# A change to a kernel

A Trainium2 kernel in raw Bass. Each change is traced through the code before it is run; then its result is given, and at the end why.

## The inputs

From the reference program:

~~~python
kernel_name = 'mk_gnn_preln_d1_gnn_r8_d8cb73'
_drawn_inputs = setup_inputs
def setup_inputs(seed: int=0):
    np.random.seed(seed)
    _w = jnp.asarray
    def _rec_inputs():
        import jax
        import jax.numpy as jnp
        _gk = jax.random.key(seed)
        x = -0.0001006 + 1 * jax.random.normal(jax.random.fold_in(_gk, 1), (12500, 48), jnp.float32)
        src = jax.random.randint(jax.random.fold_in(_gk, 2), (400000,), 0, 12500, jnp.int32)
        dst = jnp.minimum((12500 * jax.random.uniform(jax.random.fold_in(_gk, 3), (400000,)) ** 2.0).astype(jnp.int32), 99999)
        _o = jnp.argsort(dst, stable=True)
        src = src[_o]
        dst = dst[_o]
        edge_attr_32 = 0.000189758 + 1.00013 * jax.random.normal(jax.random.fold_in(_gk, 11), (400000, 32), jnp.float32)
        return (x, src, dst, edge_attr_32)
    x, src, dst, edge_attr_32 = _rec_inputs()
    def _L0_gnn_setup():
        import jax, jax.numpy as jnp
        import numpy as np
        N_NODES = 12500
        key = jax.random.key(seed)
        k1, k2, k3, k4, k5, k6 = jax.random.split(key, 6)
        node_dim, edge_dim, hidden = (48, 32, 128)
        E = 200000
        x = jax.random.normal(k1, (N_NODES, node_dim), dtype=jnp.float32)
        edge_index = jax.random.randint(k2, (2, E), 0, N_NODES, dtype=jnp.int64)
        edge_attr = jax.random.normal(k3, (E, edge_dim), dtype=jnp.float32)
        in_dim = 2 * node_dim + edge_dim
        s1 = 1.0 / np.sqrt(in_dim)
        s2 = 1.0 / np.sqrt(hidden)
        W1 = jax.random.uniform(k4, (in_dim, hidden), minval=-s1, maxval=s1, dtype=jnp.float32)
        b1 = jax.random.uniform(k5, (hidden,), minval=-s1, maxval=s1, dtype=jnp.float32)
        W2 = jax.random.uniform(k6, (hidden, node_dim), minval=-s2, maxval=s2, dtype=jnp.float32)
        b2 = jnp.zeros((node_dim,), dtype=jnp.float32)
        return {'x': x, 'edge_index': edge_index, 'edge_attr': edge_attr, 'W1': W1, 'b1': b1, 'W2': W2, 'b2': b2}
    _L0_gnn_all = _L0_gnn_setup()
    _L0_gnn_in = {k: v for k, v in _L0_gnn_all.items() if k in ('W1', 'b1', 'W2', 'b2')}
    del _L0_gnn_all
    return {'x': x, 'src': src, 'dst': dst, 'edge_attr_32': edge_attr_32, 'L0_gnn_W1': _L0_gnn_in['W1'], 'L0_gnn_b1': _L0_gnn_in['b1'], 'L0_gnn_W2': _L0_gnn_in['W2'], 'L0_gnn_b2': _L0_gnn_in['b2']}
def setup_inputs(seed=0):
    import zlib
    import numpy as np
    out = dict(_drawn_inputs(seed))
    spreads = {'L0_gnn_b2': (0.0, 0.1)}
    factors = {}
    for name, (base, spread) in spreads.items():
        noise = np.random.default_rng([zlib.crc32(name.encode()), seed]).standard_normal(out[name].shape)
        drawn = base * np.exp(spread * noise) if base else spread * noise
        out[name] = jnp.asarray(drawn.astype(out[name].dtype))
    for name, factor in factors.items():
        out[name] = (out[name] * factor).astype(out[name].dtype)
    return out
~~~

## The kernel

This version passes the check below. Parts that the changes do not touch are left out, as marked.

~~~python
from contextlib import ExitStack
import concourse.bass as bass
from concourse import mybir
F32 = mybir.dt.float32
I32 = mybir.dt.int32
F32R = mybir.dt.float32r
ALU = mybir.AluOpType
ACT = mybir.ActivationFunctionType
AX = mybir.AxisListType
ds = bass.ds
P = 128
BANK = 512
TILES = 4
SLOTS = 4
WIN = 48
# ... lines 16 to 18 left out
BLOCKS = 9
# ... lines 20 to 27 left out
EARLY = 16
EARLY_A = 32
EARLY_B = 8
# ... lines 31 to 43 left out
def gnn(nc, x_rows, x_main, x_last, x_t, src_t, src_p, dst_t, dst_n, edge_t, w1, b1, w2, b2, out_t):
    feat, n_nodes = x_t.shape
# ... lines 46 to 55 left out
    early_tiles = EARLY * TILES
    p_cols = items * e_cols // P
    span = BLOCKS * P
# ... lines 59 to 65 left out
    chunk_tiles, units = 14, 7
    chunks = node_tiles // chunk_tiles
    e_row = 64
    k_rows = e_row + edge_feat
    h_rows = 2 * feat + 1
    late = 16
    late_groups = late + 2
    front = n_nodes * 95 // 100
    pieces = 5
    front_piece = front // pieces
    gen_cols, gen_k = 500, 5
    rounds = n_nodes // (gen_cols * gen_k)
    assert hidden == P and 0 < last < P and feat == WIN and k_rows <= P
    assert chunks * chunk_tiles == node_tiles and chunk_tiles == 2 * units
    assert n_tiles == ALL_TILES and cycles > EARLY + 5
    assert BLOCKS * PARTS >= node_tiles and RUN_PARTS[0] * words <= BANK and runs == PERIOD
    assert PERIOD == 2 * SLOTS and LEAD == SLOTS and early_tiles == EARLY_A + EARLY_B + EARLY_C
    assert rounds * gen_cols * gen_k == n_nodes and front_piece * pieces == front
    a_table = nc.dram_tensor("a_table", [padded, hidden], F32).ap()
    b_table = nc.dram_tensor("b_table", [padded, hidden], F32).ap()
    dst_row = nc.dram_tensor("dst_row", [P, n_tiles], F32).ap()
    key_row = nc.dram_tensor("key_row", [P, p_cols], F32).ap()
    base_row = nc.dram_tensor("base_row", [1, groups], F32).ap()
    ctx = ExitStack()
    with ctx:
        def sb(name, shape, dt=F32):
            return ctx.enter_context(nc.sbuf_tensor(name, shape, dt))
        def sem(name):
            return ctx.enter_context(nc.semaphore(name))
        nodes = sb("nodes", [P, padded])
        src_sb = sb("src_sb", [P, n_tiles], I32)
        dst_sb = sb("dst_sb", [P, n_tiles], I32)
        dst_rel = sb("dst_rel", [P, n_tiles])
        gath = sb("gath", [P, SLOTS, TILES, hidden])
        lhs = sb("lhs", [k_rows, SLOTS, e_cols])
        rhs = sb("rhs", [k_rows, SLOTS, hidden])
        onehot = sb("onehot", [P, SLOTS, TILES, WIN])
        deg = sb("deg", [WIN, SLOTS])
        b2_deg = sb("b2_deg", [e_row + WIN, 2, feat])
        pair_ident = sb("pair_ident", [e_row + WIN, 2 * WIN])
        sums = sb("sums", [P, 2 * WIN])
        sums_p = sb("sums_p", [P, WIN])
        idx = sb("idx", [P, SLOTS, TILES], I32)
# ... lines 109 to 115 stand in the diff
        rhs_p = sb("rhs_p", [P, hidden])
        p_b2_deg = sb("p_b2_deg", [P, feat])
        p_deg = sb("p_deg", [P, 1])
        key_sb = sb("key_sb", [P, 3, p_cols])
# ... lines 120 to 126 stand in the diff
        w_ab = sb("w_ab", [h_rows, 2, 2, hidden], F32R)
        w2_sb = sb("w2_sb", [hidden, feat])
        b2_bc = sb("b2_bc", [P, feat])
        ident = sb("ident", [P, P])
        ones_col = sb("ones_col", [P, 1])
        iota_gen = sb("iota_gen", [P, gen_cols])
        iota_part = sb("iota_part", [P, 1])
        base_f = sb("base_f", [1, groups])
        base_i = sb("base_i", [1, groups], I32)
        covered = sb("covered", [P, 1])
        counted = sb("counted", [P, COUNT_PIECES])
        flag = sb("flag", [1, 1], I32)
        late_min = sb("late_min", [1, 2])
        settled = sb("settled", [1, 1], I32)
        gen_idx = sb("gen_idx", [P, 2], I32)
        gen_dst = sb("gen_dst", [P, 2])
        gen_rel = sb("gen_rel", [P, gen_k])
        gen_off = sb("gen_off", [P, gen_k])
        gen_msg = sb("gen_msg", [P, feat])
        out_sb = nodes[0:feat, 0:n_nodes]
        half_stage = chunk_tiles * 2 * hidden
        ab_stage = nodes[:, 0:2 * half_stage].rearrange("p (b j t h) -> p b j t h", b=2, j=chunk_tiles, t=2)
        win_at = 2 * half_stage
        dst_bc = nodes[e_row:e_row + WIN, win_at:win_at + SLOTS * e_cols].rearrange("p (s c) -> p s c", s=SLOTS)
        first_node = nodes[e_row:e_row + WIN, win_at + SLOTS * e_cols:win_at + SLOTS * e_cols + groups]
        bc_at = win_at + SLOTS * e_cols + groups
        base_bc = nodes[:, bc_at:bc_at + groups]
        early_at = bc_at + groups
        early_a = nodes[:, early_at:early_at + EARLY_A * feat].rearrange("p (t f) -> p t f", f=feat)
        gath_cols = gath[:].rearrange("p s t h -> p (s t h)")
        early_b = gath_cols[:, SLOTS * e_cols - EARLY_B * feat:SLOTS * e_cols].rearrange("p (t f) -> p t f", f=feat)
        assert EARLY_B * feat <= e_cols
        pack_low = (key_sb[:, 0:2, :].rearrange("p a c -> p (a c)")[:, 0:chunk_tiles * whole],
                    onehot[:].rearrange("p s t w -> p (s t w)")[:, 0:chunk_tiles * whole])
        spread_i = sq_sb[:].rearrange("p t f -> p (t f)")[:, 0:chunk_tiles * whole].rearrange(
            "p (j w) -> p j w", w=whole).bitcast(I32)
        h_pair = p_hot_sb[:].rearrange("p (b j f) -> p b j f", b=2, j=chunk_tiles)
        early_h = dst_sb[:, 0:early_tiles * feat].bitcast(F32).rearrange("p (t f) -> p t f", f=feat)
        early_parts = ((early_b, 0, EARLY_B), (early_a[:, 0:16, :], EARLY_B, 16), (early_a[:, 16:32, :], EARLY_B + 16, 16),
                       (early_c[:, 0:12, :], EARLY_B + EARLY_A, 12), (early_c[:, 12:24, :], EARLY_B + EARLY_A + 12, 12))
        held = EARLY_B + EARLY_A + 12
        p_dst_bc = nodes[e_row:e_row + WIN, 0:e_cols]
        dst_nat = dst_rel[:]
        gen_oh = h_tab[:].rearrange("p q f -> p (q f)")[:, 0:gen_k * gen_cols].rearrange("p (k c) -> p k c", k=gen_k)
        x_sb = work[:].rearrange("p (j f) -> p j f", f=feat)
        x_sb_i = x_sb.bitcast(I32)
        at = 0
        def part(cols):
            nonlocal at
            at += cols
            assert at <= node_tiles * feat
            return work[:, at - cols:at]
        p_hot = p_hot_sb[:, 0:2 * BLOCKS * P].rearrange("p (b i e) -> p b i e", b=2, i=BLOCKS)
        p_key = part(e_cols)
        assert e_cols <= chunk_tiles * feat
        p_sel = part(2 * PARTS * words).rearrange("p (b w j) -> p b w j", b=2, j=PARTS)
        p_words = part(TILES * words).rearrange("p (t w) -> p t w", t=TILES)
        p_words_i = p_words.bitcast(I32)
        p_low = part(TILES * whole).rearrange("p (t w) -> p t w", t=TILES).bitcast(I32)
        p_bits = part(TILES * whole).rearrange("p (t w) -> p t w", t=TILES).bitcast(I32)
        p_h_i = p_h[:].bitcast(I32)
        p_above = part((PARTS + 1) * TILES).rearrange("p (j t) -> p j t", t=TILES)
        p_mask = part(PARTS * TILES).rearrange("p (j t) -> p j t", t=TILES)
        p_lhs = part(e_cols)
        p_r = part(e_cols).rearrange("p (t h) -> p t h", t=TILES)
        p_onehot = part(TILES * WIN).rearrange("p (t w) -> p t w", t=TILES)
        inside = sq_sb[:].rearrange("p t f -> p (t f)").rearrange("p (b c) -> p b c", b=2)
        gen_z = gath[:, 0, 0, :]
        gen_b = gath[:, 1, 0, :]
        gen_a = gath[:, 2, 0, :]
        gen_zt = gath[:, 3, 0, :]
        ps = ctx.enter_context(nc.psum_tensor("ps", [P, 8, BANK], F32))
        ps_ab = ps[:, 0:4, :].rearrange("p s (j w) -> p s j w", j=2)
        ps_ht = ps[0:2 * feat, 4:6, 0:2 * P]
        ps_z = ps[:, 0:2, :]
        ps_sum = ps[:, 2, 0:2 * WIN]
        ps_out = ps[0:feat, 3, 0:2 * WIN]
        ps_sum_p = ps[:, 2, 2 * WIN:3 * WIN]
        ps_out_p = ps[0:feat, 3, 2 * WIN:3 * WIN]
        ps_cov = ps[0:1, 4, 0:1]
        ps_run = ps[:, 4:6, 0:RUN_PARTS[0] * words]
# ... lines 208 to 213 stand in the diff
        x_tail, xt_in, pads_zero = sem("x_tail"), sem("xt_in"), sem("pads_zero")
        w_in, we_in, w2_in = sem("w_in"), sem("we_in"), sem("w2_in")
        dst_in, dst_nat_in, src_in = sem("dst_in"), sem("dst_nat_in"), sem("src_in")
        dst_float, dst_row_stored = sem("dst_float"), sem("dst_row_stored")
        tail_zero, ident_zero, ident_ready = sem("tail_zero"), sem("ident_zero"), sem("ident_ready")
        ones_ready, iota_ready, iota_copied = sem("ones_ready"), sem("iota_ready"), sem("iota_copied")
        base_step, base_ready, base_stored, base_spread = sem("base_step"), sem("base_ready"), sem("base_stored"), sem("base_spread")
        rel_ready, pair_zero, pair_ready = sem("rel_ready"), sem("pair_zero"), sem("pair_ready")
        first_ready, inside_step = sem("first_ready"), sem("inside_step")
        cov_summed, flag_ready = sem("cov_summed"), sem("flag_ready")
        settled_step, settled_ready = sem("settled_step"), sem("settled_ready")
        stat_step, var_ready, std_ready, rstd_ready = sem("stat_step"), sem("var_ready"), sem("std_ready"), sem("rstd_ready")
        h_ready, h_turned, ht_ready = sem("h_ready"), sem("h_turned"), sem("ht_ready")
        prod_ready, ab_ready = sem("prod_ready"), sem("ab_ready")
        b_stored = [[sem(f"b_stored{k}_{b}") for b in range(2)] for k in range(len(stores))]
        a_stored = [[sem(f"a_stored{k}_{b}") for b in range(2)] for k in range(len(stores))]
        idx_ready, hot_ready, hott_ready = sem("idx_ready"), sem("hot_ready"), sem("hott_ready")
        gathered = [sem(f"gathered{u}") for u in range(SLOTS)]
        loaded = [sem(f"loaded{u}") for u in range(SLOTS)]
        dst_loaded = [sem(f"dst_loaded{u}") for u in range(SLOTS)]
        z_ready, z_added, r_ready = sem("z_ready"), sem("z_added"), sem("r_ready")
        summed, sums_copied, b2_ready = sem("summed"), sem("sums_copied"), sem("b2_ready")
        folded, out_added = sem("folded"), sem("out_added")
        out_stored = sem("out_stored")
        g_idx_in, g_e_in, g_gathered = sem("g_idx_in"), sem("g_e_in"), sem("g_gathered")
        g_z, g_step, g_r, g_turned, g_rt = sem("g_z"), sem("g_step"), sem("g_r"), sem("g_turned"), sem("g_rt")
        g_prod, g_msg, g_hot, g_sum, g_acc = sem("g_prod"), sem("g_msg"), sem("g_hot"), sem("g_sum"), sem("g_acc")
        key_step, key_stored = sem("key_step"), sem("key_stored")
        hi_ready, lo_ready, wide_zero, w_hi_ready, w_lo_ready = sem("hi_ready"), sem("lo_ready"), sem("wide_zero"), sem("w_hi_ready"), sem("w_lo_ready")
        p_key_in, p_loaded, p_dst_in = sem("p_key_in"), sem("p_loaded"), sem("p_dst_in")
        p_hot_ready, p_run_done, p_above_ready, p_mask_ready = sem("p_hot_ready"), sem("p_run_done"), sem("p_above_ready"), sem("p_mask_ready")
        p_picked, p_h_ready, p_turned, p_lhs_ready = sem("p_picked"), sem("p_h_ready"), sem("p_turned"), sem("p_lhs_ready")
        p_dst_hot, p_dst_hot_t, p_z_ready, p_r_ready = sem("p_dst_hot"), sem("p_dst_hot_t"), sem("p_z_ready"), sem("p_r_ready")
        p_b2_ready, p_summed, p_copied = sem("p_b2_ready"), sem("p_summed"), sem("p_copied")
        p_folded, p_out_added = sem("p_folded"), sem("p_out_added")
        early_in, early_step, early_var = sem("early_in"), sem("early_step"), sem("early_var")
        early_rows = [sem(f"early_rows{q}") for q in range(5)]
        early_std, early_rstd, early_ready = sem("early_std"), sem("early_rstd"), sem("early_ready")
        early_kept = sem("early_kept")
        pack_step, packed, words_kept = sem("pack_step"), sem("packed"), sem("words_kept")
        ident_copied = sem("ident_copied")
        unpack_step, p_unpacked = sem("unpack_step"), sem("p_unpacked")
# ... lines 256 to 258 left out
        dst_flat = dst_row.rearrange("p t -> (p t)").unsqueeze(0)
        key_flat = key_row.rearrange("p t -> (p t)").unsqueeze(0)
# ... lines 261 to 270 left out
        def tile_of(k, it):
            if k < LEAD:
                return early_tiles + within(k)
            k -= LEAD
            c = min(k // PERIOD, cycles - 1)
            return early_tiles + LEAD_TILES + c * CYCLE_TILES + within(k - c * PERIOD) + it * CYCLE_TILES
        def p_tile(c, it):
            return early_tiles + LEAD_TILES + GATHER_TILES + (c + it) * CYCLE_TILES
        kinds = 8
        def by_kind(rows):
            a, b = early_tiles, early_tiles + LEAD_TILES
# ... lines 282 to 309 left out
        def _(sp):
            sp.dma_start(x_sb[:, 0:chunk_tiles, :], x_main[:, 0:chunk_tiles, :]).then_inc(x_first, 16)
            sp.dma_start(x_sb[:, chunk_tiles:2 * chunk_tiles, :], x_main[:, chunk_tiles:2 * chunk_tiles, :]
                         ).then_inc(x_second, 16)
            sp.dma_start(x_sb[:, 2 * chunk_tiles:full, :], x_main[:, 2 * chunk_tiles:full, :]).then_inc(x_rest, 16)
# ... lines 315 to 323 left out
            sp.dma_start(src_sb[:, early_tiles:n_tiles], src_t[:, early_tiles:n_tiles]).then_inc(src_in, 16)
# ... lines 325 to 345 left out
            for c in range(chunks):
# ... lines 347 to 354 left out
                for k, (u0, u1) in enumerate(stores):
                    sp.wait_ge(ab_ready, c * units + u1)
                    j0, j1 = c * chunk_tiles + 2 * u0, c * chunk_tiles + 2 * u1
# ... lines 358 to 377 left out
            def store_front(k):
                part = slice(k * front_piece, (k + 1) * front_piece)
# ... lines 380 to 384 left out
                with sp.If(front_settled > 0):
                    sp.dma_start(out_t[:, part], out_sb[:, part]).then_inc(out_stored, 16)
# ... lines 387 to 452 left out
            with sp.If(front_settled < 1):
                for k in range(pieces):
                    part = slice(k * front_piece, (k + 1) * front_piece)
                    sp.dma_start(out_t[:, part], out_sb[:, part]).then_inc(out_stored, 16)
# ... lines 457 to 460 left out
        def _(pool):
# ... lines 462 to 471 left out
            nc.gpsimd.iota(key_iota[:], [[P, BLOCKS]], base=0, channel_multiplier=1,
# ... lines 473 to 476 left out
            for q, (rows, first, count) in enumerate(early_parts):
                for t in range(count):
# ... lines 479 to 518 left out
        def _(act):
            def root(c):
                act.wait_ge(var_ready, c + 1)
                nc.scalar.activation(stat[:, 3, :], stat[:, 2, :], ACT.Sqrt).then_inc(std_ready, 1)
            def keep_hi(c):
# ... lines 524 to 526 left out
                nc.scalar.copy(h_pair[:, c % 2, :, 0:feat], x_sb[:, c * chunk_tiles:(c + 1) * chunk_tiles, :]).then_inc(hi_ready, 1)
            def keep_words(c):
                part = slice(c * chunk_tiles, (c + 1) * chunk_tiles)
                act.wait_ge(packed, c + 1)
                nc.scalar.copy(h_tab[:, part, 0:feat], x_sb[:, part, :])
                nc.scalar.copy(h_tab[:, part, feat:words], pack_low[c % 2].rearrange("p (j w) -> p j w", w=whole)
# ... lines 533 to 545 left out
            act.dma_start(src_sb[:, 0:early_tiles], src_t[:, 0:early_tiles]).then_inc(early_in, 16)
# ... lines 547 to 634 left out
            def cycle(c, it, first=False, final=False):
                for j in range(PERIOD + EXTRA if final else PERIOD):
# ... lines 637 to 658 left out
                    if first and j == 5:
                        act.wait_ge(early_var, 5)
                        nc.scalar.activation(early_stat[:, 3, held:early_tiles], early_stat[:, 2, held:early_tiles], ACT.Sqrt
                                             ).then_inc(early_std, 1)
                    if c == 1 and j == 5:
                        act.wait_ge(early_ready, 4)
                    if j == 5 and c < EARLY:
                        keep_early(c, it)
                    if j == 6 and not first:
                        rectify_tail(place_p(c - 1, it))
            keep_words(3)
            keep_words(4)
            act.wait_ge(early_var, 4)
            nc.scalar.activation(early_stat[:, 3, 0:held], early_stat[:, 2, 0:held], ACT.Sqrt).then_inc(early_std, 1)
            keep_words(5)
            keep_words(6)
            weigh_b2(0, 0)
            rectify(0, 0)
            act.wait_ge(early_ready, 2)
            act.dma_start(out_sb[:, bc_at:n_nodes], x_t[:, bc_at:n_nodes]).then_inc(xt_in, 16)
            cycle(0, 0, first=True)
            cycle(1, 0)
            with act.Fori(0, EARLY - 2) as it:
                cycle(2, it)
            cycle(EARLY, 0)
            cycle(EARLY + 1, 0)
            with act.Fori(0, cycles - 3 - EARLY) as it:
                cycle(EARLY + 2, it)
            cycle(cycles - 1, 0, final=True)
            for k in range(fetched, fetched + 3):
                weigh_b2(k - 3, 0)
                rectify(k - 3, 0)
                if k % 2 == 0:
                    copy_sums(k - 3, 0)
                if k == fetched:
                    copy_sums_tail(place_p(items - 1, 0))
            act.wait_ge(flag_ready, 1)
            outside = act.value_load(flag[0:1, 0:1], min_val=0, max_val=n_edges)
            with act.If(outside > 0):
                with act.Fori(0, true_tiles) as t:
                    act.wait_ge(g_step, 6 * t + 6)
                    nc.scalar.activation(gen_z, gen_z, ACT.Relu).then_inc(g_r, 1)
                    act.wait_ge(g_turned, t + 1)
                    nc.scalar.copy(gen_zt, ps[:, 1, 0:P]).then_inc(g_rt, 1)
            with act.Else():
                act.nop()
        @block.vector
        def _(dve):
            def stats(c, between=None, aside=None):
                xc = x_sb[:, c * chunk_tiles:(c + 1) * chunk_tiles, :]
                nc.vector.tensor_reduce(stat[:, 0, :], xc, AX.X, ALU.add).then_inc(stat_step, 1)
                if between is not None:
                    split_lo(between)
                dve.wait_ge(stat_step, 4 * c + 1)
                nc.vector.scalar_tensor_tensor(
                    xc, stat[:, 0, :].unsqueeze(2).to_broadcast([P, chunk_tiles, feat]), -1.0 / feat, xc,
                    ALU.mult, ALU.add).then_inc(stat_step, 1)
                dve.wait_ge(stat_step, 4 * c + 2)
                sq = sq_sb[:, 0:chunk_tiles, :]
                nc.vector.tensor_tensor(sq, xc, xc, ALU.mult).then_inc(stat_step, 1)
                dve.wait_ge(stat_step, 4 * c + 3)
                nc.vector.tensor_reduce(stat[:, 1, :], sq, AX.X, ALU.add).then_inc(stat_step, 1)
                dve.wait_ge(stat_step, 4 * c + 4)
                nc.vector.tensor_scalar(stat[:, 2, :], stat[:, 1, :], 1.0 / feat, EPS, ALU.mult, ALU.add
                                        ).then_inc(var_ready, 1)
                if aside is not None:
                    aside()
                dve.wait_ge(std_ready, c + 1)
                if c:
                    dve.wait_ge(h_ready, c)
                nc.vector.reciprocal(stat[:, 4, :], stat[:, 3, :]).then_inc(rstd_ready, 1)
            def write_h(c):
                dve.wait_ge(rstd_ready, c + 1)
                nc.vector.scalar_tensor_tensor(
                    x_sb[:, c * chunk_tiles:(c + 1) * chunk_tiles, :], x_sb[:, c * chunk_tiles:(c + 1) * chunk_tiles, :], 0.0,
                    stat[:, 4, :].unsqueeze(2).to_broadcast([P, chunk_tiles, feat]),
                    ALU.max, ALU.mult).then_inc(h_ready, 1)
            def split_lo(c):
                dve.wait_ge(hi_ready, c + 1)
                nc.vector.tensor_tensor(h_pair[:, c % 2, :, feat:2 * feat], x_sb[:, c * chunk_tiles:(c + 1) * chunk_tiles, :],
                                        h_pair[:, c % 2, :, 0:feat].bitcast(F32), ALU.subtract).then_inc(lo_ready, 1)
            def pack_words(c):
                h, low = x_sb_i[:, c * chunk_tiles:(c + 1) * chunk_tiles, :], (1 << LOW_BITS) - 1
                words_i = pack_low[c % 2].rearrange("p (j w) -> p j w", w=whole).bitcast(I32)
                done, n = 5 * c, feat - whole
                if c >= 2:
                    dve.wait_ge(words_kept, c - 1)
                if c:
                    dve.wait_ge(packed, c)
                dve.wait_ge(h_ready, c + 1)
                nc.vector.tensor_scalar(words_i, h[:, :, 0:whole], low, WORD_SHIFT, ALU.bitwise_and,
                                        ALU.logical_shift_left).then_inc(pack_step, 1)
                for q in range(2):
                    field = ((1 << SPLIT_BITS) - 1) << SPLIT_BITS * q
                    nc.vector.tensor_scalar(spread_i[:, :, n * q:n * (q + 1)], h[:, :, whole:feat], field,
                                            FIELD_SHIFT + 2 - SPLIT_BITS * q, ALU.bitwise_and, ALU.logical_shift_left
                                            ).then_inc(pack_step, 1)
                dve.wait_ge(pack_step, done + 3)
                nc.vector.tensor_scalar(spread_i, spread_i, 2, FIELD_MARK, ALU.arith_shift_right, ALU.bitwise_xor
                                        ).then_inc(pack_step, 1)
                dve.wait_ge(hi_ready, c + 1)
                dve.wait_ge(lo_ready, c + 1)
                nc.vector.tensor_scalar(h, h, -(1 << LOW_BITS), None, ALU.bitwise_and).then_inc(pack_step, 1)
                dve.wait_ge(pack_step, done + 5)
                nc.vector.tensor_tensor(words_i, spread_i, words_i, ALU.bitwise_or).then_inc(packed, 1)
            def early_stats(q):
                xc, first, count = early_parts[q]
                part = slice(first, first + count)
                sq = sq_sb[:, 0:count, :]
                dve.wait_ge(early_rows[q], 16 * count)
                nc.vector.tensor_reduce(early_stat[:, 0, part], xc, AX.X, ALU.add).then_inc(early_step, 1)
                dve.wait_ge(early_step, 4 * q + 1)
                nc.vector.scalar_tensor_tensor(
                    xc, early_stat[:, 0, part].unsqueeze(2).to_broadcast([P, count, feat]), -1.0 / feat, xc,
                    ALU.mult, ALU.add).then_inc(early_step, 1)
                dve.wait_ge(early_step, 4 * q + 2)
                nc.vector.tensor_tensor(sq, xc, xc, ALU.mult).then_inc(early_step, 1)
                dve.wait_ge(early_step, 4 * q + 3)
                nc.vector.tensor_reduce(early_stat[:, 1, part], sq, AX.X, ALU.add).then_inc(early_step, 1)
                dve.wait_ge(early_step, 4 * q + 4)
                nc.vector.tensor_scalar(early_stat[:, 2, part], early_stat[:, 1, part], 1.0 / feat, EPS, ALU.mult, ALU.add
                                        ).then_inc(early_var, 1)
            nc.vector.memset(w_raw[:], 0.0).then_inc(pads_zero, 1)
            nc.vector.memset(h_t[2 * feat:h_rows, :, :].bitcast(F32), 1.0).then_inc(pads_zero, 1)
            nc.vector.memset(lhs[0:e_row, :, :], 0.0).then_inc(ones_ready, 1)
            dve.wait_ge(x_first, 16)
            stats(0)
            write_h(0)
            dve.wait_ge(w_hi_ready, 1)
            nc.vector.tensor_tensor(w_ab[:, 1, :, :], w_raw[:], w_ab[:, 0, :, :].bitcast(F32), ALU.subtract
                                    ).then_inc(w_lo_ready, 1)
            dve.wait_ge(x_second, 16)
            def set_pair():
                nc.vector.memset(rhs[0:e_row, :, :], 0.0).then_inc(ones_ready, 1)
                nc.vector.memset(b2_deg[:], 0.0).then_inc(pair_zero, 1)
                nc.vector.memset(pair_ident[:], 0.0).then_inc(pair_zero, 1)
                dve.wait_ge(ident_ready, 1)
                dve.wait_ge(pair_zero, 2)
                nc.vector.tensor_copy(pair_ident[0:WIN, 0:WIN], ident[0:WIN, 0:WIN]).then_inc(pair_ready, 1)
                nc.vector.tensor_copy(pair_ident[e_row:e_row + WIN, WIN:2 * WIN],
                                      ident[e_row:e_row + WIN, e_row:e_row + WIN]).then_inc(pair_ready, 1)
                nc.vector.memset(h_tab[:, node_tiles:BLOCKS * PARTS, :].bitcast(F32), 0.0).then_inc(wide_zero, 1)
            stats(1, 0, set_pair)
            write_h(1)
            dve.wait_ge(x_rest, 16)
            dve.wait_ge(x_tail, 16)
            def find_bases():
                dve.wait_ge(dst_in, 16)
                for tiles, bases in zip(by_kind(dst_sb[0:1, :]), bases_by_kind(base_f[:])):
                    nc.vector.tensor_scalar(bases, tiles[..., 0], float(n_nodes - WIN), None, ALU.min).then_inc(base_step, 1)
                dve.wait_ge(base_step, kinds)
                nc.vector.tensor_copy(base_i[:], base_f[:]).then_inc(base_ready, 1)
            def float_dst():
                dve.wait_ge(dst_nat_in, 16)
                nc.vector.tensor_copy(dst_nat, dst_nat.bitcast(I32)).then_inc(dst_float, 1)
            def split_keys():
                dve.wait_ge(src_in, 32)
                src_f, part_f, key_f = key_sb[:, 0, :].bitcast(I32), key_sb[:, 1, :], key_sb[:, 2, :]
                nc.vector.tensor_scalar(part_f, src_f, 1.0 / span, 0.25 / span - 0.5, ALU.mult, ALU.add).then_inc(key_step, 1)
                dve.wait_ge(key_step, 1)
                nc.vector.tensor_scalar(part_f, part_f, float(3 << 22), None, ALU.add).then_inc(key_step, 1)
# ... lines 820 to 822 left out
                nc.vector.scalar_tensor_tensor(key_f, part_f, -float(span), src_f, ALU.mult, ALU.add).then_inc(key_step, 1)
            def find_rel():
                dve.wait_ge(base_spread, 16)
                dve.wait_ge(iota_ready, 4)
                nc.vector.tensor_scalar(first_node[:], base_bc[0:WIN, :], iota_part[0:WIN, :], None, ALU.add
                                        ).then_inc(first_ready, 1)
                dve.wait_ge(dst_row_stored, 16)
                for rel, tiles, bases in zip(by_kind(dst_rel[:]), by_kind(dst_sb[:]), bases_by_kind(base_bc)):
                    nc.vector.tensor_tensor(rel, tiles, bases.unsqueeze(len(tiles.shape) - 1).to_broadcast(tiles.shape),
                                            ALU.subtract).then_inc(rel_ready, 1)
            def count_inside(q):
                a, b = q * n_tiles // COUNT_PIECES, (q + 1) * n_tiles // COUNT_PIECES
                rel, inner = dst_rel[:, a:b], inside[:, q % 2, 0:b - a]
                nc.vector.tensor_scalar(inner, rel, 0.0, None, ALU.is_ge).then_inc(inside_step, 1)
                dve.wait_ge(inside_step, 2 * q + 1)
                nc.vector.scalar_tensor_tensor(inner, rel, float(WIN), inner, ALU.is_lt, ALU.mult,
                                               accum_out=counted[:, q:q + 1]).then_inc(inside_step, 1)
            def sum_inside():
                dve.wait_ge(inside_step, 2 * COUNT_PIECES)
                nc.vector.tensor_reduce(covered[:], counted[:], AX.X, ALU.add).then_inc(inside_step, 1)
                nc.vector.tensor_reduce(late_min[:, 0:1], base_f[:, groups - late_groups:groups], AX.X, ALU.min
                                        ).then_inc(settled_step, 1)
                dve.wait_ge(settled_step, 1)
                nc.vector.tensor_scalar(late_min[:, 1:2], late_min[:, 0:1], float(front), None, ALU.is_ge
                                        ).then_inc(settled_step, 1)
            def set_flags():
                dve.wait_ge(cov_summed, 1)
                nc.vector.tensor_scalar(flag[:], ps_cov, -1.0, float(n_edges), ALU.mult, ALU.add
                                        ).then_inc(flag_ready, 1)
                dve.wait_ge(settled_step, 2)
                dve.wait_ge(flag_ready, 1)
                nc.vector.scalar_tensor_tensor(settled[:], flag[:], 0.0, late_min[:, 1:2], ALU.is_equal, ALU.mult
                                               ).then_inc(settled_ready, 1)
            def float_and_split():
                float_dst()
                split_keys()
            def pack_and_early():
                pack_words(0)
                early_stats(0)
            asides = {2: find_bases, 3: float_and_split, 4: pack_and_early, 5: lambda: pack_words(1), 6: lambda: pack_words(2)}
            for c in range(2, chunks):
                stats(c, c - 1, asides.get(c))
                write_h(c)
            split_lo(chunks - 1)
            find_rel()
            def write_early():
                dve.wait_ge(early_std, 1)
                nc.vector.reciprocal(early_stat[:, 4, 0:held], early_stat[:, 3, 0:held]).then_inc(early_rstd, 1)
                dve.wait_ge(early_rstd, 1)
                dve.wait_ge(rel_ready, kinds)
                for rows, first, count in ((early_b, 0, EARLY_B), (early_a, EARLY_B, EARLY_A),
                                           (early_c[:, 0:12, :], EARLY_B + EARLY_A, 12)):
                    part = slice(first, first + count)
                    nc.vector.scalar_tensor_tensor(early_h[:, part, :], rows, 0.0,
                                                   early_stat[:, 4, part].unsqueeze(2).to_broadcast([P, count, feat]),
                                                   ALU.max, ALU.mult).then_inc(early_ready, 1)
            def write_last_early():
                rows, first, count = early_parts[4]
                part = slice(first, first + count)
                dve.wait_ge(early_std, 2)
                nc.vector.reciprocal(early_stat[:, 4, part], early_stat[:, 3, part]).then_inc(early_rstd, 1)
                dve.wait_ge(early_rstd, 2)
                nc.vector.scalar_tensor_tensor(early_h[:, part, :], rows, 0.0,
                                               early_stat[:, 4, part].unsqueeze(2).to_broadcast([P, count, feat]),
                                               ALU.max, ALU.mult).then_inc(early_ready, 1)
            def make_hot(k, it):
                s, u, n = it * PERIOD + k, k % SLOTS, step_tiles(k)
                if k >= SLOTS:
                    dve.wait_ge(summed, s - SLOTS + 1)
                nc.vector.tensor_tensor(
                    onehot[:, u, 0:n, :], iota_ps.unsqueeze(1).to_broadcast([P, n, WIN]),
                    dst_rel[:, ds(tile_of(k, it), n)].unsqueeze(2).to_broadcast([P, n, WIN]),
                    ALU.is_equal).then_inc(hot_ready, 1)
            def make_hot_t(k, it):
                s, g, u = it * PERIOD + k, group_of(k, it), k % SLOTS
                dve.wait_ge(dst_loaded[u], 16 * fills(k, it))
                dve.wait_ge(loaded[u], 32 * fills(k, it))
                if k >= SLOTS:
                    dve.wait_ge(z_ready, s - SLOTS + 1)
                    dve.wait_ge(b2_ready, s - SLOTS + 1)
                cols = step_tiles(k) * P
                nc.vector.tensor_scalar(lhs[0:WIN, u, 0:cols], dst_bc[:, u, 0:cols], first_node[:, ds(g, 1)], None,
                                        ALU.is_equal, ALU.add, accum_out=deg[:, u:u + 1]).then_inc(hott_ready, 1)
            def add_z(k, it):
                s, u = it * PERIOD + k, k % SLOTS
                dve.wait_ge(z_ready, s + 1)
                n = step_tiles(k)
                dve.wait_ge(gathered[u], 16 * n * fills(k, it))
                z = gath[:, u, 0:n, :].rearrange("p t h -> p (t h)")
                nc.vector.tensor_tensor(z, ps_z[:, k % 2, 0:n * P], z, ALU.add).then_inc(z_added, 1)
            def add_out(k, it, after_p=None, beside_p=None):
                bases = [dve.value_load(base_i[0:1, ds(group_of(k - 1 + h, it), 1)], min_val=0, max_val=n_nodes - WIN)
                         for h in range(2)]
                dve.wait_ge(folded, it * (PERIOD // 2) + k // 2 + 1)
                if beside_p is not None:
                    dve.wait_ge(p_folded, beside_p + 1)
                if after_p is not None:
                    dve.wait_ge(p_out_added, after_p + 1)
                for h in range(2):
                    if k > 1 or h:
                        dve.wait_ge(out_added, it * PERIOD + k - 1 + h)
                    nc.vector.tensor_tensor(out_sb[:, ds(bases[h], WIN)], ps_out[:, h * WIN:(h + 1) * WIN],
                                            out_sb[:, ds(bases[h], WIN)], ALU.add).then_inc(out_added, 1)
            def key_hot(t, c, it):
# ... lines 927 to 933 left out
                nc.vector.tensor_tensor(
                    p_hot[:, t % 2, :, :], p_key[:, t * P:(t + 1) * P].unsqueeze(1).to_broadcast([P, BLOCKS, P]),
                    key_iota_ps.unsqueeze(2).to_broadcast([P, BLOCKS, P]), ALU.is_equal).then_inc(p_hot_ready, 1)
            def part_masks(c, it):
# ... lines 938 to 940 left out
                nc.vector.tensor_tensor(
                    p_above, src_sb[:, ds(p_tile(c, it), TILES)].unsqueeze(1).to_broadcast([P, PARTS + 1, TILES]),
                    part_from[:].unsqueeze(2).to_broadcast([P, PARTS + 1, TILES]), ALU.is_ge).then_inc(p_above_ready, 1)
# ... lines 944 to 948 left out
            def sum_picked(t, c, it):
# ... lines 950 to 953 left out
                nc.vector.tensor_reduce(p_words[:, t, :], p_sel[:, t % 2, :, :], AX.X, ALU.add
# ... lines 955 to 978 left out
            def dst_hot_tail(tile, place, first=False):
                if not first:
                    dve.wait_ge(p_summed, place)
                nc.vector.tensor_tensor(
                    p_onehot, iota_ps.unsqueeze(1).to_broadcast([P, TILES, WIN]),
                    dst_rel[:, ds(tile, TILES)].unsqueeze(2).to_broadcast([P, TILES, WIN]),
                    ALU.is_equal).then_inc(p_dst_hot, 1)
            def dst_hot_t_tail(g, place, first=False):
# ... lines 987 to 991 left out
                nc.vector.tensor_scalar(p_lhs[e_row:e_row + WIN, :], p_dst_bc, first_node[:, ds(g, 1)], None,
                                        ALU.is_equal, ALU.add, accum_out=p_deg[e_row:e_row + WIN, :]
                                        ).then_inc(p_dst_hot_t, 1)
            def add_out_tail(g, place, it, k):
# ... lines 996 to 998 left out
                nc.vector.tensor_tensor(out_sb[:, ds(base, WIN)], ps_out_p, out_sb[:, ds(base, WIN)], ALU.add
# ... lines 1000 to 1099 left out
            with dve.If(outside > 0):
                dve.wait_ge(iota_ready, 6)
                with dve.Fori(0, true_tiles) as t:
# ... lines 1103 to 1108 left out
                    nc.vector.tensor_scalar(gen_dst[:, 0:1], gen_dst[:, 1:2], -1.0, 1.0, ALU.mult, ALU.add
                                            ).then_inc(g_step, 1)
                    dve.wait_ge(g_step, 6 * t + 3)
                    nc.vector.scalar_tensor_tensor(gen_dst[:, 1:2], gen_idx[:, 1:2], 1.0, gen_dst[:, 0:1],
                                                   ALU.add, ALU.mult).then_inc(g_step, 1)
                    dve.wait_ge(g_step, 6 * t + 4)
                    nc.vector.scalar_tensor_tensor(gen_rel[:], gen_dst[:, 1:2].to_broadcast([P, gen_k]), -1.0,
                                                   gen_off[:], ALU.add, ALU.subtract)
                    dve.wait_ge(g_gathered, 32 * (t + 1))
                    dve.wait_ge(g_z, t + 1)
                    nc.vector.tensor_tensor(gen_z, ps[:, 0, 0:hidden], gen_b, ALU.add).then_inc(g_step, 1)
                    dve.wait_ge(g_step, 6 * t + 5)
                    nc.vector.tensor_tensor(gen_z, gen_z, gen_a, ALU.add).then_inc(g_step, 1)
                    dve.wait_ge(g_prod, t + 1)
                    nc.vector.tensor_tensor(gen_msg[:], ps[:, 2, 0:feat], b2_bc[:], ALU.add).then_inc(g_msg, 1)
                    dve.wait_ge(g_step, 6 * t + 6)
                    dve.sem_inc(waited)
                    with dve.Fori(0, rounds) as r:
                        k = t * rounds + r
                        nc.vector.tensor_tensor(gen_oh[:], iota_gen[:].unsqueeze(1).to_broadcast([P, gen_k, gen_cols]),
                                                gen_rel[:].unsqueeze(2).to_broadcast([P, gen_k, gen_cols]),
# ... lines 1130 to 1133 left out
                        part = out_sb[:, ds(r * (gen_k * gen_cols), gen_k * gen_cols)].rearrange(
                            "p (k n) -> p k n", k=gen_k)
                        nc.vector.tensor_tensor(part, ps[0:feat, 3:3 + gen_k, 0:gen_cols], part, ALU.add).then_inc(g_acc, 1)
# ... lines 1137 to 1140 left out
        def _(pe):
# ... lines 1142 to 1195 left out
            def run_p(r, c, it):
# ... lines 1197 to 1199 left out
                for i in range(BLOCKS):
                    first, m = i + RUN_PARTS[0] * BLOCKS * q, RUN_PARTS[q]
                    mm = nc.tensor.matmul(
                        ps_run[:, q, 0:m * words].rearrange("p (j w) -> p j w", j=m), p_hot[:, t % 2, i, :],
                        h_tab[:, first:first + BLOCKS * (m - 1) + 1:BLOCKS, :],
                        start=(i == 0), stop=(i == BLOCKS - 1))
# ... lines 1206 to 1295 left out
            with pe.If(outside > 0):
                pe.wait_ge(out_added, fetched)
                pe.wait_ge(p_out_added, items + EARLY)
                with pe.Fori(0, true_tiles) as t:
                    pe.wait_ge(g_e_in, 16 * (t + 1))
                    pe.sem_inc(waited)
                    nc.tensor.matmul(ps[:, 0, 0:hidden], lhs[e_row:k_rows, 1, 0:P], rhs[e_row:k_rows, 0, :],
                                     start=True, stop=True).then_inc(g_z, 1)
                    pe.wait_ge(g_r, t + 1)
                    nc.tensor.transpose(ps[:, 1, 0:P], gen_z, ident[:]).then_inc(g_turned, 1)
                    pe.wait_ge(g_rt, t + 1)
                    nc.tensor.matmul(ps[:, 2, 0:feat], gen_zt, w2_sb[:], start=True, stop=True).then_inc(g_prod, 1)
                    pe.wait_ge(g_msg, t + 1)
                    pe.sem_inc(waited)
                    with pe.Fori(0, rounds) as r:
                        pe.wait_ge(g_hot, t * rounds + r + 1)
                        for k in range(gen_k):
                            mm = nc.tensor.matmul(ps[0:feat, 3 + k, 0:gen_cols], gen_msg[:], gen_oh[:, k, :].bitcast(F32),
# ... lines 1314 to 1347 left out
~~~

## The check

Each version is built for the chip and then run in the instruction-level simulator with its race detector on. The run must end, and the outputs must be finite and agree with the reference within bounds. A version can fail by a data race, a semaphore race, a deadlock, NaN or inf, wrong values, a read of memory that it has not written, or a refusal by the build. The simulator fills memory that was never written with NaN and refuses most reads of bytes that still belong to an earlier tile. The race detector takes semaphore waits and drains, with what follows from them, as order. Queue order serves between TensorE's matmuls and transposes, except in the row-tile case below; on another engine it does not order a compute instruction's write after an earlier compute instruction's read, whatever the distance. It also counts as data races, when nothing orders them, two engines on one PSUM bank and 32-partition quadrant, reads included; two matmuls from different row tiles of one tiling mode into one bank and quadrant; and two Pool instructions in which different Q7 cores both read or both write the same 16 partitions, the cores being counted from each operand's start partition. A wait on an engine's compute instruction covers its earlier compute instructions. Most reads of SBUF or PSUM bytes last written under another tensor's name are refused, padding included.

## Change 1, to the kernel above

~~~diff
--- before.py
+++ after.py
@@ -109,7 +109,6 @@
         work = sb("work", [P, node_tiles * feat])
         h_tab = sb("h_tab", [P, BLOCKS * PARTS, words], F32R)
         early_c = sb("early_c", [P, EARLY_C, feat])
-        early_stat = sb("early_stat", [P, 5, early_tiles])
         p_hot_sb = sb("p_hot", [P, 2 * chunk_tiles * 2 * feat], F32R)
         early_now = sb("early_now", [P, TILES, feat])
         p_h = sb("p_h", [P, TILES, feat])
@@ -120,7 +119,6 @@
         key_iota = sb("key_iota", [P, BLOCKS])
         part_from = sb("part_from", [P, PARTS + 1])
         sq_sb = sb("sq_sb", [P, 16, feat])
-        stat = sb("stat", [P, 5, chunk_tiles])
         ident_r = sb("ident_r", [P, P], F32R)
         h_t = sb("h_t", [h_rows, HT_SLOTS, 2 * P], F32R)
         w_raw = sb("w_raw", [h_rows, 2, hidden])
@@ -208,6 +206,11 @@
         ps_p = ps[:, 6, :]
         iota_ps = ps[:, 7, 0:WIN]
         key_iota_ps = ps[:, 7, WIN:WIN + BLOCKS]
+        stat_at = WIN + BLOCKS
+        early_stat_at = stat_at + 5 * chunk_tiles
+        stat = ps[:, 7, stat_at:early_stat_at].rearrange("p (q j) -> p q j", q=5)
+        early_stat = ps[:, 7, early_stat_at:early_stat_at + 5 * early_tiles].rearrange("p (q t) -> p q t", q=5)
+        assert early_stat_at + 5 * early_tiles <= BANK
         stores = ((0, 3), (3, 7))
         store_of = [k for k, (u0, u1) in enumerate(stores) for _ in range(u0, u1)]
         x_first, x_second, x_rest = sem("x_first"), sem("x_second"), sem("x_rest")
~~~

### Trace

1. The diff, hunk by hunk.
- Hunk 1 removes the SBUF tensor `early_stat` [P, 5, early_tiles].
- Hunk 2 removes the SBUF tensor `stat` [P, 5, chunk_tiles].
- Hunk 3 redefines both names as fp32 views of PSUM bank 7, behind `iota_ps` and `key_iota_ps`, and adds an assert. No semaphore or wait changes.

2. Columns in bank 7. `iota_ps` takes 0:48 and `key_iota_ps` 48:57. `stat_at` = 57 and `early_stat_at` = 57 + 5·14 = 127. `early_tiles` = 16·4 = 64, so `early_stat` ends at 127 + 320 = 447 ≤ 512 and the assert holds. The four views are disjoint, and all span 128 partitions, so they share every quadrant.

3. Operand legality. The Trainium skill, "PSUM — Partial Sum Buffer", allows VectorE and ScalarE 4-byte writes and allows VectorE at most one tensor input from PSUM. All writes here are fp32 at offsets that are multiples of 4 bytes.
- `scalar_tensor_tensor(xc, stat[:, 0, :]..., -1.0 / feat, xc, ...)`: one PSUM input; `xc` is in SBUF.
- `write_h`, `write_early`, `write_last_early`: `x_sb` or `rows` in SBUF plus one PSUM input.
- `tensor_scalar`, `reciprocal`, `Sqrt`: a single source, PSUM to PSUM.
No printed Pool or DMA line names either view, so the printed operands are legal.

4. First reads. Row 0 comes from `tensor_reduce` and is read after `stat_step` ≥ 4c+1. Row 1 is read after 4c+4, row 2 after `var_ready`, row 3 after `std_ready`, and row 4 after `rstd_ready`. All of these writes now go through `ps`. For `early_stat`, the Sqrt over 0:`held` (8+32+12 = 52) waits on `early_var` ≥ 4, which covers parts of 8+16+16+12 = 52. Columns 52:64 wait on `early_var` ≥ 5. Every read has its writer.

5. Bank sharing for `stat`. Does ScalarE's `root(c)` meet a VectorE access to bank 7? `root(c)` waits on `var_ready` ≥ c+1, which covers the earlier VectorE instructions. After that increment VectorE runs `aside()` and then `dve.wait_ge(std_ready, c + 1)`. The asides are therefore the only window.
- c = 0: no aside.
- c = 1: `set_pair`, SBUF only.
- c = 2: `find_bases`, SBUF only.
- c = 3: `float_dst`, `split_keys`; the printed lines are SBUF only, and lines 820 to 822 are left out.
- c = 5, 6: `pack_words(1)`, `pack_words(2)`, SBUF only.
- c = 4: `pack_and_early`, taken in step 6.

6. Trip c = 4. `stats(4, 3, ...)` raises `var_ready` to 5, which releases `root(4)`. Its `activation(stat[:, 3, :], stat[:, 2, :], ACT.Sqrt)` reads columns 85:99 and writes 99:113 of bank 7. VectorE then runs `pack_words(0)` and `early_stats(0)`. The latter has `tensor_reduce(early_stat[:, 0, part], ...)`, which writes columns 127:135, then reads them, and writes rows 1 and 2.

Does any VectorE wait in the aside follow `root(4)`? The waits are `h_ready` ≥ 1, `pack_step`, `early_step` (all VectorE's own), `early_rows[0]` ≥ 128, `hi_ready` ≥ 1 and `lo_ready` ≥ 1.
- `hi_ready` ≥ 1 is `keep_hi(0)`. `split_lo(0)` consumed it inside `stats(1)`, before `var_ready` reached 2, so it precedes `root(4)` and cannot cover it.
- `words_kept` is waited on only for c ≥ 2.
- `early_rows[0]` counts 16 per row, the DMA increment; the loop body on Pool that fills these rows is left out.
- `std_ready` ≥ 5 is waited on only after the aside.

In the other direction, `root(4)` waits on `var_ready` alone, and that was raised before the aside. The ScalarE call sites are left out, but a wait there on the end of the aside is not among the printed lines. The same skill page states that two engines on one bank and quadrant collide even at disjoint columns, and the check counts this as a data race. Nothing printed orders the pair.

7. Remaining places. After `early_var` ≥ 4, ScalarE's Sqrt on `early_stat[:, 3, 0:held]` uses bank 7. In `cycle` with `first and j == 5`, the second Sqrt does too, while VectorE's `make_hot` and `key_hot` read `iota_ps` and `key_iota_ps` in that bank. The VectorE call order is left out, so this second conflict is possible but not shown. The writer of `iota_ps` (`iota_copied`) is also left out.

8. Weighing. Space, legality and first reads close in steps 2 to 4. The first fault is at c = 4: ScalarE's `root(4)` and VectorE's `early_stats(0)` touch bank 7 on all four quadrants with no wait between them. The detector judges by semaphore order, so this does not depend on timing. The conflict with the iota reads ranks second. The forecast is a data race by PSUM bank conflict.

Verdict before the run: it fails with a data race (chance of passing: 5 in 100).

### Result

The version failed with a data race.

~~~text
PsumBankConflict: PSUM bank conflict (core 0): Activation READ(ps) and the earlier DVE WRITE(ps) both use PSUM bank 7, partitions 0-31, and nothing orders them: the earlier instruction is DVE instruction #68 and engine Activation is only synchronized with DVE instructions through #61.
Prior Instruction I-4405 : DVE TensorReduce wait:S[early_rows0]>=128 out=[dt.float32@ps_set+3711:[[4096, 128], [1, 8]]] in=[dt.float32@gath_set+1664:[[2048, 128], [48, 8], [1, 48]]] op=AluOpType.add axis=AxisListType.X  update:S[early_step]++1
Current Instruction I-2649 : ACT Activation wait:S[var_ready]>=5 out=[dt.float32@ps_set+3683:[[4096, 128], [1, 14]]] in=[dt.float32@ps_set+3669:[[4096, 128], [1, 14]], 0, 1, 0] func=ActivationFunctionType.Sqrt  update:S[std_ready]++1
~~~

## Why change 1 failed

Another version passed the same check. Against the failing version (the hunks that bear on the fault; 3 others are left out):

~~~diff
--- before.py
+++ after.py
@@ -109,6 +109,7 @@
         work = sb("work", [P, node_tiles * feat])
         h_tab = sb("h_tab", [P, BLOCKS * PARTS, words], F32R)
         early_c = sb("early_c", [P, EARLY_C, feat])
+        early_stat = sb("early_stat", [P, 5, early_tiles])
         p_hot_sb = sb("p_hot", [P, 2 * chunk_tiles * 2 * feat], F32R)
         early_now = sb("early_now", [P, TILES, feat])
         p_h = sb("p_h", [P, TILES, feat])
@@ -119,6 +120,7 @@
         key_iota = sb("key_iota", [P, BLOCKS])
         part_from = sb("part_from", [P, PARTS + 1])
         sq_sb = sb("sq_sb", [P, 16, feat])
+        stat = sb("stat", [P, 5, chunk_tiles])
         ident_r = sb("ident_r", [P, P], F32R)
         h_t = sb("h_t", [h_rows, HT_SLOTS, 2 * P], F32R)
         w_raw = sb("w_raw", [h_rows, 2, hidden])
@@ -204,13 +206,12 @@
         ps_cov = ps[0:1, 4, 0:1]
         ps_run = ps[:, 4:6, 0:RUN_PARTS[0] * words]
         ps_p = ps[:, 6, :]
+        mean_ps = ps[:, 6, 0:chunk_tiles]
+        rstd_ps = ps[:, 6, chunk_tiles:2 * chunk_tiles]
+        early_mean_ps = ps[:, 6, 2 * chunk_tiles:2 * chunk_tiles + held]
+        early_rstd_ps = ps[:, 6, 2 * chunk_tiles + held:2 * chunk_tiles + 2 * held]
         iota_ps = ps[:, 7, 0:WIN]
         key_iota_ps = ps[:, 7, WIN:WIN + BLOCKS]
-        stat_at = WIN + BLOCKS
-        early_stat_at = stat_at + 5 * chunk_tiles
-        stat = ps[:, 7, stat_at:early_stat_at].rearrange("p (q j) -> p q j", q=5)
-        early_stat = ps[:, 7, early_stat_at:early_stat_at + 5 * early_tiles].rearrange("p (q t) -> p q t", q=5)
-        assert early_stat_at + 5 * early_tiles <= BANK
         stores = ((0, 3), (3, 7))
         store_of = [k for k, (u0, u1) in enumerate(stores) for _ in range(u0, u1)]
         x_first, x_second, x_rest = sem("x_first"), sem("x_second"), sem("x_rest")
@@ -767,12 +768,13 @@
             def early_stats(q):
                 xc, first, count = early_parts[q]
                 part = slice(first, first + count)
+                mean = early_mean_ps[:, part] if first < held else early_stat[:, 0, part]
                 sq = sq_sb[:, 0:count, :]
                 dve.wait_ge(early_rows[q], 16 * count)
-                nc.vector.tensor_reduce(early_stat[:, 0, part], xc, AX.X, ALU.add).then_inc(early_step, 1)
+                nc.vector.tensor_reduce(mean, xc, AX.X, ALU.add).then_inc(early_step, 1)
                 dve.wait_ge(early_step, 4 * q + 1)
                 nc.vector.scalar_tensor_tensor(
-                    xc, early_stat[:, 0, part].unsqueeze(2).to_broadcast([P, count, feat]), -1.0 / feat, xc,
+                    xc, mean.unsqueeze(2).to_broadcast([P, count, feat]), -1.0 / feat, xc,
                     ALU.mult, ALU.add).then_inc(early_step, 1)
                 dve.wait_ge(early_step, 4 * q + 2)
                 nc.vector.tensor_tensor(sq, xc, xc, ALU.mult).then_inc(early_step, 1)
~~~

The change puts `stat` and `early_stat` into PSUM bank 7, where ScalarE's Sqrt and VectorE's statistics meet. Bank 7 starts at 7·512 = 3584, so the message's 3711, 3669 and 3683 are columns 127, 85 and 99: `early_stat[:, 0, part]`, `stat[:, 2, :]` and `stat[:, 3, :]`.

In `stats(4, ...)` the `tensor_scalar` raises `var_ready` to 5 and releases `root(4)`. It is likely #61: the six instructions of `pack_words(0)` then make the `tensor_reduce` of `early_stats(0)` #68. `dve.wait_ge(std_ready, c + 1)` comes only after `aside()`, so I-4405 and I-2649 are unordered.

The rule comes from the Trainium skill, "PSUM — Partial Sum Buffer", and the message agrees: two engines on one bank and quadrant collide even at disjoint columns. The original had the same waits; there both tensors lay in SBUF at separate bytes.

The repair restores `sb("stat", ...)` and `sb("early_stat", ...)`, so the Sqrt no longer touches PSUM, and `early_stats` writes its row sums to `early_mean_ps` in bank 6 for the parts before `held`, and to `early_stat` in SBUF for the last part. This cures the reported pair. The lines using `ps_p`, also bank 6, are left out.

A chip would be harmed whenever the two overlap in time: that page reports status 1004, wrong reads and dropped writes (not run on a chip).

The trace in hindsight. Step 6 decided it, naming both instructions and columns 127:135, 85:99 and 99:113, which match the message. Step 6 rested on left-out ScalarE call sites; the message settles that ScalarE is synchronized only through #61. Step 5 rested on left-out lines of `split_keys`; no conflict was reported there first. Step 7's second conflict, the Sqrt on `early_stat` against the reads of `iota_ps` and `key_iota_ps`, rested on left-out call order and was not reached. The passing version does not have it, since that Sqrt's operands are back in SBUF.

To carry over. When a small tensor that ScalarE and VectorE share moves from SBUF into PSUM, list every instruction one engine issues between its signal to the other and its wait for the reply, and check whether any touches the same bank and quadrant; disjoint columns do not protect it.
